# A change to a kernel

A Trainium2 kernel in Tile. Each change is traced through the code before it is run; then its result is given, and at the end why.

## The inputs

From the reference program:

~~~python
kernel_name = 'mk_macaron_d1_jaxref_r4_6a38c8'
~~~

The reference program's inputs, by name, type and shape:

~~~text
L0_attn_resid: float32 [2, 1024, 1024]
L0_attn_Wq: float32 [1024, 1024]
L0_attn_Wk: float32 [1024, 256]
L0_attn_Wv: float32 [1024, 256]
L0_attn_Wo: float32 [1024, 1024]
L0_ffn_gate_w: float32 [8, 1024]
L0_ffn_base_w: float32 [1024, 1024]
L0_ffn_base_b: float32 [1024]
L0_ffn_lora_A: float32 [8, 16, 1024]
L0_ffn_lora_B: float32 [8, 1024, 16]
~~~

## The kernel

This version passes the check below.

~~~python
from collections import deque
from contextlib import ExitStack
import concourse.bass as bass
import concourse.tile as tile
from concourse import mybir
from concourse.masks import make_identity
from concourse._compat import with_exitstack
FP = mybir.dt.float32
HP = mybir.dt.float16
I32 = mybir.dt.int32
AF = mybir.ActivationFunctionType
ALU = mybir.AluOpType
AX = mybir.AxisListType
B, T, D = 2, 1024, 1024
NH, NKV, DH, GRP = 32, 8, 32, 4
E, R = 8, 16
P = 128
KB = D // P
NT = B * T // P
TPB = T // P
EPS = 1e-5
XS = 1024.0
MROW = 32768.0
NEG = 57344.0
LATE = TPB
ATT = [t for t in range(NT) if t != LATE] + [LATE]
LOOK = [6, 6, 4, 4, 3, 3, 3, 3]
BATCH = 4
SKEW = 2
AHEAD = 5
NEARLY = 3
LOFF = 2
SB, LB = 3, 2
@with_exitstack
def kernel_body(
    ctx: ExitStack,
    tc: tile.TileContext,
    x_in: bass.AP,
    wb_in: bass.AP,
    a_in: bass.AP,
    g_in: bass.AP,
    lb_in: bass.AP,
    bias_in: bass.AP,
    wq_in: bass.AP,
    wk_in: bass.AP,
    wv_in: bass.AP,
    wo_in: bass.AP,
    cos_in: bass.AP,
    sin_in: bass.AP,
    out: bass.AP,
):
    nc = tc.nc
    xf = x_in.rearrange("b t d -> (b t) d")
    of = out.rearrange("b t d -> (b t) d")
    const = ctx.enter_context(tc.tile_pool(name="const", bufs=1))
    wres = ctx.enter_context(tc.tile_pool(name="wres", bufs=1))
    small = ctx.enter_context(tc.tile_pool(name="small", bufs=SB))
    xp = ctx.enter_context(tc.tile_pool(name="xp", bufs=5))
    fpool = ctx.enter_context(tc.tile_pool(name="f32", bufs=1))
    hlp = ctx.enter_context(tc.tile_pool(name="hl", bufs=2))
    tp = ctx.enter_context(tc.tile_pool(name="tp", bufs=5))
    dram = ctx.enter_context(tc.tile_pool(name="dram", bufs=1, space=bass.MemoryType.DRAM))
    p_dense = ctx.enter_context(tc.tile_pool(name="p_dense", bufs=2, space=bass.MemoryType.PSUM))
    p_misc = ctx.enter_context(tc.tile_pool(name="p_misc", bufs=1, space=bass.MemoryType.PSUM))
    rp = ctx.enter_context(tc.tile_pool(name="rp", bufs=1))
    stat = ctx.enter_context(tc.tile_pool(name="stat", bufs=1))
    p_s1 = ctx.enter_context(tc.tile_pool(name="p_s1", bufs=2, space=bass.MemoryType.PSUM))
    p_s2 = ctx.enter_context(tc.tile_pool(name="p_s2", bufs=2, space=bass.MemoryType.PSUM))
    p_av = ctx.enter_context(tc.tile_pool(name="p_av", bufs=1, space=bass.MemoryType.PSUM))
    ident = const.tile([P, P], FP)
    make_identity(nc, ident)
    negid = const.tile([P, P], HP)
    nc.gpsimd.tensor_scalar(negid, ident, NEG, 0.0, ALU.mult, ALU.add)
    cmask = const.tile([P, P], HP)
    nc.gpsimd.memset(cmask, 0.0)
    nc.gpsimd.affine_select(
        out=cmask, in_=cmask, compare_op=ALU.is_ge, fill=-NEG, base=0,
        pattern=[[-1, P]], channel_multiplier=1,
    )
    tri = const.tile([P, E, E], FP)
    nc.gpsimd.memset(tri, 1.0)
    nc.gpsimd.affine_select(
        out=tri, in_=tri, compare_op=ALU.is_gt, fill=0.0, base=0,
        pattern=[[1, E], [-1, E]], channel_multiplier=0,
    )
    mhalf = const.tile([P, 1], FP)
    nc.gpsimd.memset(mhalf, -0.5)
    half = const.tile([P, 1], FP)
    nc.gpsimd.memset(half, 0.5)
    ones = const.tile([P, DH], FP)
    nc.gpsimd.memset(ones, 1.0)
    cosT = const.tile([P, TPB, DH // 2], FP)
    sinT = const.tile([P, TPB, DH], FP)
    bb = const.tile([P, D], FP)
    qst = [stat.tile([P, NH, P], HP, name=f"qst{j}") for j in range(2)]
    kst = stat.tile([P, NKV, P], HP)
    kts = stat.tile([P, TPB + 1, NKV, P], HP)
    vas = stat.tile([P, TPB + 2, NKV, DH], FP)
    wss = [stat.tile([P, 2, KB // 2, 512], HP, name=f"ws{j}") for j in range(3)]
    nc.gpsimd.memset(kst[:, :, 3 * DH : 3 * DH + 2], -MROW)
    nc.gpsimd.memset(kst[:, :, 3 * DH + 2 :], 0.0)
    xts, Ts = {}, {}
    pinned = [True]
    def pin(ins):
        if pinned[0]:
            tc.keep_in_program_order(ins)
    late = {}
    def load_x(t):
        xt = xp.tile([P, D], FP, name="xt")
        pin(nc.sync.dma_start(out=xt, in_=late["x"] if t == LATE and late else xf[bass.ts(t, P), :]))
        xts[t] = xt
    load_x(0)
    wb = wres.tile([P, 2, 2, KB, 512], HP)
    ag = wres.tile([P, 2, KB, P + E], HP)
    lbh = wres.tile([P, D], HP)
    lbl = wres.tile([P, D], HP)
    wstr = dram.tile([5, 2, P, 2, KB // 2, 512], HP)
    HK = KB // 2
    S, INV = {}, {}
    stream = deque()
    stage_ctx = ExitStack()
    stg = stage_ctx.enter_context(tc.tile_pool(name="stg", bufs=1))
    junk = stg.tile([P, 1, HK, 512], HP, name="junk").to_broadcast([P, 2, HK, 512])
    def piece(slot, srcs, h, eng):
        if slot < 0:
            st = wss[slot].rearrange("p a k n -> p (a k n)").bitcast(FP)
            st = st.rearrange("p (k n) -> p k n", n=512)
        elif slot >= 3:
            st = (qst + [kts[:, HK : 2 * HK]])[slot - 3]
            st = st.rearrange("p k h c -> p (k h c)" if slot == 5 else "p h c -> p (h c)")
            st = st.bitcast(FP).rearrange("p (k n) -> p k n", n=512)
        else:
            st = stg.tile([P, HK, 512], FP, name=f"st{slot}")
        c = 0
        for src in srcs:
            n = src.shape[1]
            ins = eng.dma_start(
                out=st[:, :, c : c + n],
                in_=src[h * (D // 2) : (h + 1) * (D // 2), :].rearrange("(k p) n -> p k n", p=P),
            )
            pin(ins)
            c += n
        return st
    def squares(aps, junk):
        am = small.tile([P, 2], FP, name="am")
        for j, (ap, jk) in enumerate(zip(aps, junk)):
            nc.scalar.activation(jk, ap, AF.Square, accum_out=am[:, j : j + 1])
        return am
    def pow2(am, name, least=None):
        sq = small.tile([P, 1], FP, name="sq")
        nc.vector.tensor_tensor(sq, am[:, 0:1], am[:, 1:2], ALU.add)
        nc.vector.tensor_scalar(sq, sq, 2.0**-120, 2.0**120, ALU.max, ALU.min)
        every = p_s2.tile([P, GRP, P], FP, name="s2")[:, 0, :]
        nc.tensor.matmul(every, lhsT=sq.to_broadcast([P, P]), rhs=ident, start=True, stop=True)
        ar = small.tile([P, 1], FP, name="ar")
        nc.vector.tensor_reduce(ar, every, AX.X, ALU.max)
        nc.gpsimd.tensor_tensor(ar, ar, half, ALU.pow)
        e = small.tile([P, 1], FP, name="e")
        nc.vector.tensor_scalar(e.bitcast(I32), ar.bitcast(I32), 0x7F800000, None, ALU.bitwise_and)
        if least is not None:
            nc.vector.tensor_tensor(e, e, least, ALU.max)
        tag = "_".join(map(str, name))
        s = const.tile([P, 1], FP, name="s_" + tag)
        nc.vector.reciprocal(s, e)
        nc.vector.tensor_scalar(s, s, 16384.0, None, ALU.mult)
        inv = const.tile([P, 1], FP, name="i_" + tag)
        nc.gpsimd.tensor_scalar(inv, e, 1.0 / 16384.0, 0.0, ALU.mult, ALU.add)
        S[name], INV[name] = s, inv
    marks = {}
    def split(hi, lo, src, s, k):
        if k % 4 == 3:
            nc.gpsimd.tensor_scalar(hi, src, s, 0.0, ALU.mult, ALU.add)
        else:
            nc.scalar.activation(hi, src, AF.Copy, scale=s)
        nc.vector.scalar_tensor_tensor(lo, src, s, hi, ALU.mult, ALU.subtract)
    def base_squares(n, sts):
        return squares(sts, [wb[:, n, 0, h * HK : (h + 1) * HK, :] for h in range(2)])
    def prep_base(n, sts, am):
        least = const.tile([P, 1], FP, name=f"lb{n}")
        if n == 0:
            nc.vector.scalar_tensor_tensor(least, INV["a",], 2.0**32, INV["l",], ALU.mult, ALU.mult)
        else:
            nc.vector.tensor_scalar(least, INV["b", 0], 16384.0, None, ALU.mult)
        pow2(am, ("b", n), least)
        if n == 0:
            inva2 = const.tile([P, 1], FP)
            nc.vector.scalar_tensor_tensor(inva2, INV["a",], 2.0, INV["l",], ALU.mult, ALU.mult)
            nc.vector.tensor_tensor(inva2, inva2, S["b", 0], ALU.mult)
            S["inva2"] = inva2
        for k in range(KB):
            split(wb[:, n, 0, k, :], wb[:, n, 1, k, :], sts[k // HK][:, k % HK, :], S["b", n], k)
        u = const.tile([P, 1], FP, name=f"uf{n}")
        nc.gpsimd.tensor_scalar(u, INV["b", n], 0.5 / XS, 0.0, ALU.mult, ALU.add)
        S["uf", n] = u
    def prep_gate(sts):
        pow2(squares(sts, [ag[:, 0, h * HK : (h + 1) * HK, :] for h in range(2)]), ("a",))
        for h in range(2):
            k = slice(h * HK, (h + 1) * HK)
            split(ag[:, 0, k], ag[:, 1, k], sts[h], S["a",], 0)
        cg = const.tile([P, 1], FP)
        nc.gpsimd.tensor_scalar(cg, INV["a",], 1.0 / XS, 0.0, ALU.mult, ALU.add)
        S["cg"] = cg
    def prep_lora(st):
        c = const.tile([P, 2], FP, name="sl")
        nc.vector.tensor_copy(c[:, 0:1], S["l",])
        nc.vector.scalar_tensor_tensor(c[:, 1:2], INV["b", 0], S["l",], S["b", 1], ALU.mult, ALU.mult)
        for n in range(2):
            h, s = bass.ts(n, 512), c[:, n : n + 1]
            nc.scalar.activation(lbh[:, h], st[:, h], AF.Copy, scale=s)
            nc.vector.scalar_tensor_tensor(lbl[:, h], st[:, h], s, lbh[:, h], ALU.mult, ALU.subtract)
        nc.scalar.mul(bb, bb, 0.5)
    KV = [wk_in, wv_in]
    CHUNKS = {
        2: (KV, [(("k",), 0, 256), (("v",), 256, 512)]),
        0: ([wq_in[:, 0:512]], [(("q", 0), 0, 512)]),
        1: ([wq_in[:, 512:1024]], [(("q", 1), 0, 512)]),
        3: ([wo_in[:, 0:512]], [(("o", 0), 0, 512)]),
        4: ([wo_in[:, 512:1024]], [(("o", 1), 0, 512)]),
    }
    staged, written = {}, set()
    def stage(ci, h, slot, eng):
        staged[ci, h] = piece(slot, CHUNKS[ci][0], h, eng)
    kth = kts[:, 0:HK].rearrange("p k h c -> p (k h c)")
    kth = kth.rearrange("p (a k n) -> p a k n", a=2, n=512)
    vah = vas[:, 2:].rearrange("p t g d -> p (t g d)").bitcast(HP)
    vah = vah.rearrange("p (a k n) -> p a k n", a=2, n=512)
    outs = wss + [kth, vah]
    sums = {}
    def stream_squares(ci):
        if (ci, 0) not in staged or (ci, 1) not in staged or ci in sums:
            return
        sts = [staged[ci, h] for h in range(2)]
        sums[ci] = [
            squares([st[:, :, c0:c1] for st in sts], [junk[:, j, :, 0 : c1 - c0] for j in range(2)])
            for _, c0, c1 in CHUNKS[ci][1]
        ]
    def prep_stream(ci, slots, after, keep, nxt):
        parts = CHUNKS[ci][1]
        stream_squares(ci)
        sts = [staged.pop((ci, h)) for h in range(2)]
        yield
        yield
        for (name, c0, c1), am in zip(parts, sums.pop(ci)):
            pow2(am, name)
        yield
        for h in range(2):
            sp = outs[slots[h]]
            for k in range(HK):
                for name, c0, c1 in parts:
                    split(sp[:, 0, k, c0:c1], sp[:, 1, k, c0:c1], sts[h][:, k, c0:c1], S[name], k)
                if k == 1 and nxt is not None:
                    stream_squares(nxt)
                yield
            nc.scalar.dma_start(out=wstr[ci, h], in_=sp)
            if keep:
                stream.append((ci, sp))
            if after[h]:
                stage(*after[h], nc.sync)
            yield True
    def prep_rest():
        yield from prep_stream(2, (0, 1), [(1, 0, 0), (1, 1, 1)], True, 3)
        yield from prep_stream(3, (4, 3), [(4, 0, 2), (4, 1, 5)], False, 0)
        yield from prep_stream(0, (2, 0), [None, None], True, 1)
        for j in range(2):
            nc.gpsimd.memset(qst[j][:, :, 3 * DH :], 0.0)
        yield from prep_stream(1, (1, 2), [None, None], True, 4)
        yield from prep_stream(4, (0, 1), [None, None], False, None)
    def scales():
        for n in range(2):
            c = const.tile([P, 1], FP, name=f"cs{n}")
            nc.vector.scalar_tensor_tensor(
                c, INV["q", n], 2.0**26 / (DH**0.5), INV["k",], ALU.mult, ALU.mult
            )
            S["cs", n] = c
            u = const.tile([P, 1], FP, name=f"uo{n}")
            nc.vector.scalar_tensor_tensor(
                u, INV["v",], 1024.0, INV["o", n], ALU.mult, ALU.mult
            )
            S["uo", n] = u
    class Split:
        def __init__(self, n):
            self.hl = hlp.tile([P, 2 * D], HP, name="hl")
            self.tt = tp.tile([P, 2 * KB, P], HP, name="tt")
            self.n, self.done = n, 0
        def add(self, src, act=False):
            w, i = D // self.n, self.done
            src = src[:, i * w : (i + 1) * w]
            hi = self.hl[:, 2 * i * w : (2 * i + 1) * w]
            if act:
                nc.scalar.copy(hi, src)
            else:
                nc.gpsimd.tensor_scalar(hi, src, 1.0, 0.0, ALU.mult, ALU.add)
            nc.vector.tensor_tensor(self.hl[:, (2 * i + 1) * w : (2 * i + 2) * w], src, hi, ALU.subtract)
            m = 2 * KB // self.n
            pin(
                nc.sync.dma_start_transpose(
                    out=self.tt[:, i * m : (i + 1) * m, :], in_=self.hl[:, 2 * i * w : (2 * i + 2) * w]
                )
            )
            self.done += 1
        def high(self, k):
            m = KB // self.n
            return self.tt[:, k // m * 2 * m + k % m, :]
        def low(self, k):
            m = KB // self.n
            return self.tt[:, k // m * 2 * m + m + k % m, :]
    def layernorm(xt, act=False, n=1):
        st = small.tile([P, 2, 6], FP, name="bst")
        for c in range(2):
            nc.vector.bn_stats(st[:, c, :], xt[:, bass.ts(c, 512)])
        mv = small.tile([P, 2], FP, name="mv")
        nc.vector.bn_aggr(mv, st.rearrange("p a b -> p (a b)"))
        ve = small.tile([P, 1], FP, name="ve")
        nc.gpsimd.tensor_scalar(ve, mv[:, 1:2], EPS, None, ALU.add)
        r = small.tile([P, 1], FP, name="r")
        nc.gpsimd.tensor_tensor(r, ve, mhalf, ALU.pow)
        n1 = small.tile([P, 1], FP, name="n1")
        nc.vector.scalar_tensor_tensor(n1, ve, r, r, ALU.mult, ALU.mult)
        nc.vector.tensor_scalar(n1, n1, -0.5 * XS, 1.5 * XS, ALU.mult, ALU.add)
        rs = small.tile([P, 1], FP, name="rs")
        nc.vector.tensor_tensor(rs, n1, r, ALU.mult)
        nb = small.tile([P, 1], FP, name="nb")
        nc.vector.scalar_tensor_tensor(nb, mv[:, 0:1], -1.0, rs, ALU.mult, ALU.mult)
        xn = fpool.tile([P, D], FP, name="xn")
        sp = Split(n)
        for i in range(n):
            c = bass.ts(i, D // n)
            marks["xn"] = nc.scalar.activation(xn[:, c], xt[:, c], AF.Identity, bias=nb, scale=rs)
            sp.add(xn, act)
        return sp
    def dense(ps, tt, wsel, n=512, last=True):
        for k in range(KB):
            wh, wl = wsel(k)
            th, tl = tt.high(k), tt.low(k)
            nc.tensor.matmul(ps, lhsT=th, rhs=wh, start=(k == 0), stop=False)
            nc.tensor.matmul(ps, lhsT=th, rhs=wl, start=False, stop=False)
            nc.tensor.matmul(ps, lhsT=tl, rhs=wh, start=False, stop=(last and k == KB - 1))
            if k % 2 == 1:
                yield
    turn = [2]
    def prefetch(ci):
        for h in range(2):
            w = wss[turn[0] % 3]
            turn[0] += 1
            nc.sync.dma_start(out=w, in_=wstr[ci, h])
            stream.append((ci, w))
    order = deque()
    def dense_streamed(ps, tt, ci):
        halves = []
        for h in range(2):
            c, w = stream.popleft()
            assert c == ci
            halves.append(w)
        def wsel(k):
            w = halves[k // (KB // 2)]
            return w[:, 0, k % (KB // 2), :], w[:, 1, k % (KB // 2), :]
        yield from dense(ps, tt, wsel)
        if order:
            prefetch(order.popleft())
    def ffn(xt, tt, done):
        psa = p_misc.tile([P, 512], FP, name="misc")
        yield from dense(psa[:, 0 : P + E], tt, lambda k: (ag[:, 0, k, :], ag[:, 1, k, :]))
        for n in range(2):
            c = bass.ts(n, 512)
            nc.gpsimd.tensor_tensor(xt[:, c], xt[:, c], bb[:, c], ALU.add)
        lg = small.tile([P, E], FP, name="lg")
        nc.scalar.activation(lg, psa[:, P : P + E], AF.Copy, scale=S["cg"])
        nv = small.tile([P, 1], FP, name="nv")
        nc.vector.tensor_reduce(nv, lg, AX.X, ALU.max, negate=True)
        ex = small.tile([P, E], FP, name="ex")
        nc.scalar.activation(ex, lg, AF.Exp, bias=nv)
        fe = lg.unsqueeze(1).to_broadcast([P, E, E])
        ee = lg.unsqueeze(2).to_broadcast([P, E, E])
        lw = small.tile([P, E, R], FP, name="lw", bufs=1)
        gt, eq = lw[:, :, 0:E], lw[:, :, E : 2 * E]
        nc.vector.tensor_tensor(gt, fe, ee, ALU.is_gt)
        nc.vector.tensor_tensor(eq, fe, ee, ALU.is_equal)
        nc.vector.tensor_tensor(eq, eq, tri, ALU.mult)
        nc.vector.tensor_tensor(gt, gt, eq, ALU.add)
        rk = small.tile([P, E], FP, name="rk")
        nc.vector.tensor_reduce(rk, gt, AX.X, ALU.add)
        nc.vector.scalar_tensor_tensor(ex, rk, 1.5, ex, ALU.is_lt, ALU.mult)
        sm = small.tile([P, 1], FP, name="sm")
        nc.vector.tensor_reduce(sm, ex, AX.X, ALU.add)
        nc.vector.reciprocal(sm, sm)
        nc.vector.tensor_scalar(ex, ex, sm, S["inva2"], ALU.mult, ALU.mult)
        nc.vector.tensor_tensor(
            lw, psa[:, 0:P].rearrange("p (e r) -> p e r", r=R),
            ex.unsqueeze(2).to_broadcast([P, E, R]), ALU.mult,
        )
        yield True
        psb = [None, None]
        lh = ll = None
        for n in range(2):
            ps = p_dense.tile([P, 512], FP, name="pd")
            psb[n] = ps
            yield from dense(
                ps, tt, lambda k: (wb[:, n, 0, k, :], wb[:, n, 1, k, :]), last=False
            )
            if n == 0:
                pst = p_misc.tile([P, 512], FP, name="misc")
                nc.tensor.transpose(pst[:, 0:P], lw.rearrange("p e r -> p (e r)"), ident)
                lh = small.tile([P, P], HP, name="lh", bufs=LB)
                ll = small.tile([P, P], HP, name="ll", bufs=LB)
                nc.scalar.copy(lh, pst[:, 0:P])
                nc.vector.tensor_tensor(ll, pst[:, 0:P], lh, ALU.subtract)
                yield
            c = bass.ts(n, 512)
            nc.tensor.matmul(ps, lhsT=lh, rhs=lbh[:, c], start=False, stop=False)
            nc.tensor.matmul(ps, lhsT=lh, rhs=lbl[:, c], start=False, stop=False)
            nc.tensor.matmul(ps, lhsT=ll, rhs=lbh[:, c], start=False, stop=True)
            nc.vector.scalar_tensor_tensor(xt[:, c], ps, S["uf", n], xt[:, c], ALU.mult, ALU.add)
            done(n)
            if n == 0:
                yield True
    def stage_a1(t):
        tt = layernorm(xts[t], t < 2)
        yield
        def done(n):
            if n == 1:
                Ts["x2", t] = layernorm(xts[t])
                if t == LATE:
                    late["x"] = dram.tile([P, D], FP, name="xlate")
                    nc.sync.dma_start(out=late["x"], in_=xts.pop(t))
        yield from ffn(xts[t], tt, done)
        yield True
    def rope(ps, n, nh, i):
        qs = rp.tile([P, 16, DH], FP, name="qs")[:, 0:nh, :]
        nc.scalar.activation(qs, ps.rearrange("p (h d) -> p h d", d=DH), AF.Copy, scale=2.0**-23)
        t1 = rp.tile([P, 16, DH], FP, name="t1")[:, 0:nh, :]
        t2 = rp.tile([P, 16, DH], FP, name="t2")[:, 0:nh, :]
        H = DH // 2
        nc.vector.tensor_tensor(
            t1.rearrange("p h (a d) -> p (h a) d", a=2),
            qs.rearrange("p h (a d) -> p (h a) d", a=2),
            cosT[:, i, :].unsqueeze(1).to_broadcast([P, 2 * nh, H]), ALU.mult,
        )
        nc.gpsimd.tensor_tensor(
            t2[:, :, 0:H], qs[:, :, H:DH],
            sinT[:, i, 0:H].unsqueeze(1).to_broadcast([P, nh, H]), ALU.mult,
        )
        nc.gpsimd.tensor_tensor(
            t2[:, :, H:DH], qs[:, :, 0:H],
            sinT[:, i, H:DH].unsqueeze(1).to_broadcast([P, nh, H]), ALU.mult,
        )
        nc.vector.tensor_tensor(t1, t1, t2, ALU.add)
        return t1
    KT, VA, QS, CTX, CT = {}, {}, {}, {}, {}
    def kv_out(t, ps):
        i = t % TPB
        k1 = rope(ps[:, 0:256], 256, NKV, i)
        va = vas[:, t % (TPB + 2)]
        nc.scalar.activation(
            va, ps[:, 256:512].rearrange("p (g d) -> p g d", d=DH), AF.Copy, scale=2.0**-20
        )
        VA[t] = va
        ks = kst
        nc.scalar.copy(ks[:, :, 0:DH], k1)
        nc.vector.tensor_tensor(ks[:, :, DH : 2 * DH], k1, ks[:, :, 0:DH], ALU.subtract)
        nc.vector.tensor_copy(ks[:, :, 2 * DH : 3 * DH], ks[:, :, 0:DH])
        kt = kts[:, (t + TPB) % (TPB + 1)]
        nc.sync.dma_start_transpose(out=kt, in_=ks.rearrange("p g c -> p (g c)"))
        KT[t] = kt
    def q_out(t, n, ps):
        qs = QS[t] = qst[t % 2]
        q1 = rope(ps, 512, 16, t % TPB)
        h = slice(n * 16, n * 16 + 16)
        nc.scalar.copy(qs[:, h, 0:DH], q1)
        nc.vector.tensor_tensor(qs[:, h, 2 * DH : 3 * DH], q1, qs[:, h, 0:DH], ALU.subtract)
        nc.vector.tensor_copy(qs[:, h, DH : 2 * DH], qs[:, h, 0:DH])
        ready[t] = n + 1
        if t == LATE and n == 1:
            late["q"] = dram.tile([P, NH, P], HP, name="qlate")
            nc.sync.dma_start(out=late["q"], in_=qs)
    def stage_a2(t):
        tt = Ts.pop(("x2", t))
        for ci in (2, 0, 1):
            ps = p_dense.tile([P, 512], FP, name="pd")
            yield from dense_streamed(ps, tt, ci)
            if ci == 2:
                kv_out(t, ps)
            else:
                q_out(t, ci, ps)
            yield True
    def first_a2(ts):
        tts = [Ts.pop(("x2", t)) for t in ts]
        for ci in (2, 0, 1):
            pss = [p_dense.tile([P, 512], FP, name="pd") for t in ts]
            for h in range(2):
                c, w = stream.popleft()
                assert c == ci
                for tt, ps in zip(tts, pss):
                    for k in range(HK):
                        kk = h * HK + k
                        th, tl = tt.high(kk), tt.low(kk)
                        nc.tensor.matmul(ps, lhsT=th, rhs=w[:, 0, k, :], start=(kk == 0), stop=False)
                        nc.tensor.matmul(ps, lhsT=th, rhs=w[:, 1, k, :], start=False, stop=False)
                        nc.tensor.matmul(ps, lhsT=tl, rhs=w[:, 0, k, :], start=False, stop=(kk == KB - 1))
                yield
            for t, ps in zip(ts, pss):
                if ci == 2:
                    kv_out(t, ps)
                else:
                    q_out(t, ci, ps)
    def qt_load(t, g):
        q = qtp.tile([P, GRP, P], HP, name="qt")
        nc.sync.dma_start_transpose(
            out=q, in_=QS[t][:, g * GRP : (g + 1) * GRP, :].rearrange("p h c -> p (h c)")
        )
        return q
    def unit_s1(t, g):
        b0 = t - t % TPB
        L = t - b0 + 1
        q = Ts.pop(("q1", (t, g)))
        mx = small.tile([P, TPB, GRP], FP, name="mx")
        for j in reversed(range(L)):
            ps = p_s1.tile([P, GRP, P], FP, name="s1")
            diag = j == L - 1
            off = diag and L > LOFF
            pem = diag and not off
            for h in range(GRP):
                nc.tensor.matmul(
                    ps[:, h, :], lhsT=q[0 : 3 * DH, h, :], rhs=KT[b0 + j][0 : 3 * DH, g, :],
                    start=(not pem or h == 0), stop=not pem,
                )
            if pem:
                nc.tensor.matmul(
                    ps, lhsT=negid, rhs=cmask.unsqueeze(1).to_broadcast([P, GRP, P]),
                    start=False, stop=True,
                )
            if off:
                sm = pp.tile([P, GRP, P], FP, name="sm", bufs=1)
                nc.scalar.copy(sm, ps)
                nc.gpsimd.affine_select(
                    out=sm, in_=sm, compare_op=ALU.is_ge, fill=-3.0e38, base=0,
                    pattern=[[0, GRP], [-1, P]], channel_multiplier=1,
                )
                ps = sm
            nc.vector.tensor_reduce(mx[:, j, :], ps, AX.X, ALU.max)
            yield
        if L > 1:
            m = small.tile([P, GRP], FP, name="m4")
            nc.vector.tensor_reduce(m, mx[:, 0:L, :].rearrange("p j h -> p h j"), AX.X, ALU.max)
        else:
            m = mx[:, 0, :]
        hs = slice(g * GRP, (g + 1) * GRP)
        mh = QS[t][:, hs, 3 * DH]
        ml = QS[t][:, hs, 3 * DH + 1]
        nc.vector.tensor_scalar(mh, m, 1.0 / MROW, None, ALU.mult)
        nc.vector.scalar_tensor_tensor(ml, m, 1.0 / MROW, mh, ALU.mult, ALU.subtract)
        Ts["q2", t, g] = qt_load(t, g)
    pend = deque()
    ready = {}
    avt = [None]
    class Context:
        def __init__(self):
            self.tt = tp.tile([P, 2 * KB, P], HP, name="tt")
        def high(self, k):
            return self.tt[:, k, :]
        def low(self, k):
            return self.tt[:, KB + k, :]
    def av_batch():
        t, g, L, us = pend.popleft()
        if us[0][0] == 0:
            avt[0] = p_av.tile([P, 2, P], FP, name="av")
        av = avt[0]
        prev = None
        for n, (j, p32) in enumerate(reversed(us)):
            for i, w in enumerate((VA[t - t % TPB + j][:, g, :], ones)):
                for h in range(GRP):
                    rows = slice(h * DH, (h + 1) * DH)
                    with ExitStack() as st:
                        if prev is not None:
                            st.enter_context(tc.high_priority())
                            st.enter_context(tc.issue_after(prev.ins))
                        prev = nc.tensor.matmul(
                            av[rows, i, :], lhsT=w, rhs=p32[:, h, :],
                            start=(us[0][0] == 0 and n == 0 and i == 0), stop=(us[-1][0] == L - 1 and n == len(us) - 1),
                            skip_group_check=True, tile_position=(0, h * DH),
                        )
        if us[-1][0] == L - 1:
            o = pp.tile([P, 2, P], FP, name="o", bufs=2)
            nc.scalar.copy(o, av)
            rc = pp.tile([P, P], FP, name="rc", bufs=1)
            nc.vector.reciprocal(rc, o[:, 1, :])
            if t not in CTX:
                CTX[t] = Context()
            c = CTX[t]
            o2 = pp.tile([P, P], FP, name="o2", bufs=2)
            nc.vector.tensor_tensor(o2, o[:, 0, :], rc, ALU.mult)
            nc.scalar.copy(c.high(g), o2)
            nc.gpsimd.tensor_tensor(c.low(g), o2, c.high(g), ALU.subtract)
            if g == NKV - 1:
                CT[t] = CTX.pop(t)
    def av_add(t, g, j, L, p32):
        if not pend or len(pend[-1][3]) == BATCH or pend[-1][0:2] != (t, g):
            pend.append((t, g, L, []))
        pend[-1][3].append((j, p32))
        after = 0
        while len(pend) > 1:
            after = sum(len(b[3]) for b in list(pend)[1:])
            if after < SKEW:
                break
            av_batch()
    s2_ins = []
    def behind(g, n):
        while True:
            if len(s2_ins) > n:
                with tc.issue_after(s2_ins[-1 - n]):
                    v = next(g, 0)
            else:
                v = next(g, 0)
            if v == 0:
                return
            yield v
    def unit_s2(t, g):
        b0 = t - t % TPB
        L = t - b0 + 1
        q = Ts.pop(("q2", t, g))
        cs = S["cs", g // 4]
        for j in range(L):
            ps = p_s2.tile([P, GRP, P], FP, name="s2")
            ins = nc.tensor.matmul(
                ps.rearrange("p h k -> p (h k)"), lhsT=KT[b0 + j][:, g, :],
                rhs=q.rearrange("p h k -> p (h k)"), start=True, stop=True,
            )
            s2_ins.append(ins.ins)
            p32 = pp.tile([P, GRP, P], FP, name="p32", bufs=8)
            nc.scalar.activation(p32, ps, AF.Exp, scale=cs)
            if j == L - 1:
                nc.gpsimd.affine_select(
                    out=p32, in_=p32, compare_op=ALU.is_ge, fill=0.0, base=0,
                    pattern=[[0, GRP], [1, P]], channel_multiplier=-1,
                )
            av_add(t, g, j, L, p32)
            yield
    def stage_c1(t):
        while t not in CT:
            av_batch()
        tt = CT.pop(t)
        xt = xts[t]
        for n in range(2):
            ps = p_dense.tile([P, 512], FP, name="pd")
            yield from dense_streamed(ps, tt, 3 + n)
            c = bass.ts(n, 512)
            nc.vector.scalar_tensor_tensor(xt[:, c], ps, S["uo", n], xt[:, c], ALU.mult, ALU.add)
            if n == 0:
                yield True
        Ts["x3", t] = layernorm(xt)
        yield True
    def stage_c2(t):
        xt = xts[t]
        def done(n):
            if t == LATE:
                c = bass.ts(n, 512)
                nc.sync.dma_start(out=of[bass.ts(t, P), c], in_=xt[:, c])
            elif n == 1:
                nc.sync.dma_start(out=of[bass.ts(t, P), :], in_=xt)
        yield from ffn(xt, Ts.pop(("x3", t)), done)
        xts.pop(t)
        for u in {LATE - 1: (t + 5, t + 6), NT - 5: (LATE,), LATE: ()}.get(t, (t + 5,)):
            if u < NT:
                load_x(u)
        yield True
    def roundrobin(gens):
        gens = list(gens)
        while gens:
            for g in list(gens):
                try:
                    next(g)
                    yield
                except StopIteration:
                    gens.remove(g)
    agst = wss[0].rearrange("p a k n -> p (a k n)").bitcast(FP)
    agst = agst.rearrange("p (a k n) -> p a k n", a=2, n=256)[:, :, :, 0 : P + E]
    for h in range(2):
        for src, c in ((a_in, slice(0, P)), (g_in, slice(P, P + E))):
            pin(
                nc.sync.dma_start(
                    out=agst[:, h, :, c],
                    in_=src[h * (D // 2) : (h + 1) * (D // 2), :].rearrange("(k p) n -> p k n", p=P),
                )
            )
    gst = [agst[:, h] for h in range(2)]
    lst = xp.tile([P, D], FP, name="xt")
    pin(nc.sync.dma_start(out=lst, in_=lb_in))
    b0 = [piece(h - 2, [wb_in[:, 0:512]], h, nc.sync) for h in range(2)]
    load_x(1)
    a1 = [stage_a1(t) for t in range(4)]
    next(a1[0])
    with tc.issue_after(marks["xn"].ins):
        b1 = [piece(3 + h, [wb_in[:, 512:1024]], h, nc.scalar) for h in range(2)]
        stage(2, 0, 0, nc.scalar)
        stage(2, 1, 1, nc.scalar)
    prep_gate(gst)
    am = base_squares(0, b0)
    pow2(squares([lst[:, bass.ts(h, 512)] for h in range(2)], [lbh[:, bass.ts(h, 512)] for h in range(2)]), ("l",))
    prep_base(0, b0, am)
    load_x(2)
    am = base_squares(1, b1)
    next(a1[1])
    pin(nc.sync.dma_start(out=bb, in_=bias_in.partition_broadcast(P)))
    prep_base(1, b1, am)
    prep_lora(lst)
    stage(3, 0, 2, nc.sync)
    stage(3, 1, 5, nc.sync)
    stage(0, 0, 3, nc.sync)
    stage(0, 1, 4, nc.sync)
    next(a1[2])
    pin(nc.sync.dma_start(out=cosT, in_=cos_in.rearrange("(i p) d -> p i d", p=P)))
    pin(nc.sync.dma_start(out=sinT, in_=sin_in.rearrange("(i p) d -> p i d", p=P)))
    load_x(3)
    load_x(4)
    pinned[0] = False
    pr = prep_rest()
    def chunk(g):
        for end in g:
            yield
            if end:
                return
    START = (0, 0, 0, 1, 1, 1, 2, 2, 2, "f", "f", 3, "f", 3, "f", 3, "f", "f")
    f2 = None
    for t in START:
        if t == "f":
            f2 = f2 or first_a2([0, 1])
            while not stream:
                next(pr)
            next(f2)
            continue
        for _ in chunk(a1[t]):
            if len(stream) < 3:
                next(pr, None)
    for _ in f2:
        pass
    for _ in pr:
        pass
    scales()
    stage_ctx.close()
    qtp = ctx.enter_context(tc.tile_pool(name="qt", bufs=5, reuse_waits="tile"))
    pp = ctx.enter_context(tc.tile_pool(name="pp", bufs=2, reuse_waits="tile"))
    units = [(t, g) for t in ATT for g in range(NKV)]
    gens = {}
    def flush(_):
        while pend:
            av_batch()
        yield True
    STAGES = {"a1": stage_a1, "a2": stage_a2, "c1": stage_c1, "c2": stage_c2, "av": flush}
    SIZE = {"a1": 5.3, "a2": 5, "c1": 5.5, "c2": 5.3, "av": 0}
    def chunks(p):
        for key in p:
            if key not in gens:
                gens[key] = STAGES[key[0]](key[1])
            for end in gens[key]:
                yield
                if end:
                    break
    NORMAL = "c2 c2 c2 a2 c1 a2 a1 c1 a2 a1 a1"
    SEQS = {
        2: "a2 c2 c2 c2 c1 c1 a2 a2",
        LATE: "c2 c2 c2 av a1 a2 a1 c1 a2 c1 a2 a1",
        LATE + 1: "c2 c2 a2 a2 a1 a1 a1 a2 c2",
        LATE + 2: "a2 c1 a2 a1 c1 a2 a1 a1",
        NT - 2: "c2 c2 a2 c1 a2 c1 a2",
        NT - 1: "c2- c2 c1 c2 c1 c2",
    }
    def plan(s):
        if s == 0:
            return [("a1", 4)] * 3
        if s == NT:
            return (
                [("c2", NT - 2)] * 2 + [("av", s)] + [("c1", NT - 1)] * 2
                + [("c2", NT - 2)] * 1 + [("c1", LATE)] * 2
                + [("c2", NT - 1)] * 3 + [("c2", LATE)] * 3
            )
        tile = {
            "a2": s + 1 if 2 <= s + 1 < NT else None,
            "a1": s + 2 if 5 <= s + 2 < NT else None,
            "c1": s - 1 if s - 1 != LATE else None,
            "c2": s - 2 if s >= 2 else None,
            "c2-": s - 3,
            "c2+": s - 1,
            "av": s,
        }
        return [(k[:2], tile[k]) for k in SEQS.get(s, NORMAL).split() if tile[k] is not None]
    plans = [plan(s) for s in range(NT + 1)]
    for p in plans:
        left = {}
        for k, t in p:
            if k in ("a2", "c1"):
                order.append(left.setdefault((k, t), [2, 0, 1] if k == "a2" else [3, 4]).pop(0))
    def qt1(u):
        if u < len(units):
            Ts["q1", units[u]] = qt_load(*units[u])
    maxima = [0]
    def look(u):
        while maxima[0] < min(u, len(units)):
            v = maxima[0]
            maxima[0] += 1
            if v + 1 < u or u % (LATE * NKV):
                qt1(v + 1)
            yield from unit_s1(*units[v])
    def step(s):
        p = plans[s]
        for k, t in p:
            if k == "a1" and t in xts and (k, t) not in gens:
                gens[k, t] = stage_a1(t)
                next(gens[k, t])
        npieces = sum(SIZE[k] for k, _ in p)
        dn = behind(chunks(p), 3 * AHEAD if s < NEARLY else AHEAD)
        if s == LATE:
            t = ATT[s]
            while ready.get(t, 0) < 1:
                next(dn)
            u = s * NKV
            qt1(u)
            for _ in look(u + LOOK[t % TPB]):
                next(dn, None)
                next(dn, None)
            for _ in dn:
                pass
            return
        t = s if s < NT else LATE
        pos = ATT.index(t) * NKV
        if s == NT:
            npieces = 8
        nslots = (t % TPB + 1) * NKV
        done = 0
        slot = 0
        for g in range(NKV):
            u = pos + g + 1 + LOOK[t % TPB]
            if s == LATE - 1:
                u = min(u, LATE * NKV)
            if s == NT - 1 and g == 3:
                QS[LATE] = qst[LATE % 2]
                nc.sync.dma_start(out=QS[LATE], in_=late["q"])
            if u < len(units) and units[u][0] != t and s < NT - 1:
                while s != LATE - 1 and ready.get(units[u][0], 0) < (1 if units[u][1] < 4 else 2):
                    next(dn)
                    done += 1
            s1 = look(u)
            for _ in unit_s2(t, g):
                next(s1, None)
                slot += 1
                while done < npieces * slot / nslots:
                    next(dn, None)
                    done += 1
            for _ in s1:
                pass
        for _ in dn:
            pass
    prefetch(order.popleft())
    qt1(0)
    for _ in look(LOOK[0]):
        pass
    for s in range(NT + 1):
        step(s)
_OUTS = [((2, 1024, 1024), "float32")]
def _rope_tables():
    import math
    import numpy as np
    f = np.float32
    idx = np.arange(0, DH, 2, dtype=f) / f(DH)
    freq = f(1.0 / (2.0 * math.pi)) * np.power(f(500000.0), -idx, dtype=f)
    factor, lo, hi, l0 = 32.0, 1.0, 4.0, 2048
    scaled = np.where(freq < f(lo / l0), freq / f(factor), freq)
    smooth = np.clip((f(l0) * freq - f(lo)) / f(hi - lo), f(0.0), f(1.0))
    mid = (f(1.0) - smooth) * (freq / f(factor)) + smooth * freq
    freq = np.where((freq >= f(lo / l0)) & (freq <= f(hi / l0)), mid, scaled)
    phase = (f(2.0 * math.pi) * np.arange(T, dtype=f))[:, None] * freq[None, :]
    cos, sin = np.cos(phase), np.sin(phase)
    return (
        np.ascontiguousarray(cos.astype(f)),
        np.ascontiguousarray(np.concatenate([-sin, sin], axis=-1).astype(f)),
    )
def kernel(**inputs):
    import numpy as _np
    import concourse.bacc as _bacc
    import concourse.tile as _tile
    from concourse import mybir as _mybir
    from concourse.bass_utils import run_bass_kernel_spmd as _run
    cos, sin = _rope_tables()
    lay = {
        "x": inputs["L0_attn_resid"],
        "wb": inputs["L0_ffn_base_w"].T,
        "la": inputs["L0_ffn_lora_A"].reshape(E * R, D).T,
        "gw": inputs["L0_ffn_gate_w"].T,
        "lb": inputs["L0_ffn_lora_B"].transpose(0, 2, 1).reshape(E * R, D),
        "bias": inputs["L0_ffn_base_b"],
        "wq": inputs["L0_attn_Wq"],
        "wk": inputs["L0_attn_Wk"],
        "wv": inputs["L0_attn_Wv"],
        "wo": inputs["L0_attn_Wo"],
        "cos": cos,
        "sin": sin,
    }
    nc = _bacc.Bacc("TRN2", target_bir_lowering=False, num_devices=1)
    arrays, args = {}, []
    for name, a in lay.items():
        a = _np.ascontiguousarray(a)
        arrays[f"in_{name}_dram"] = a
        args.append(nc.dram_tensor(f"in_{name}_dram", a.shape, _mybir.dt.from_np(a.dtype), kind="ExternalInput").ap())
    for i, (shape, dtype) in enumerate(_OUTS):
        dt = _mybir.dt.from_np(_np.dtype(dtype))
        args.append(nc.dram_tensor(f"out_{i}_dram", shape, dt, kind="ExternalOutput").ap())
    with _tile.TileContext(nc, schedule_with_timeline_sim=True) as tc:
        kernel_body(tc, *args)
    r = _run(nc, [arrays], core_ids=[0])
    got = tuple(r.results[0][f"out_{i}_dram"] for i in range(len(_OUTS)))
    return got[0]
~~~

## The check

Each version is built for the chip and then run in the instruction-level simulator with its race detector on. The run must end, and the outputs must be finite and agree with the reference within bounds. A version can fail by a data race, a semaphore race, a deadlock, NaN or inf, wrong values, a read of memory that it has not written, or a refusal by the build. The simulator fills memory that was never written with NaN and refuses most reads of bytes that still belong to an earlier tile. Tile gives a tile its slot at its first write; tiles of one tag take their slots in the order in which the code first writes them, while other ready work may be reordered; a deadlock over slots is found when the kernel is built.

## Change 1, to the kernel above

~~~diff
--- before.py
+++ after.py
@@ -671,6 +671,11 @@
                     yield
                 except StopIteration:
                     gens.remove(g)
+    def chunk(g):
+        for end in g:
+            yield
+            if end:
+                return
     agst = wss[0].rearrange("p a k n -> p (a k n)").bitcast(FP)
     agst = agst.rearrange("p (a k n) -> p a k n", a=2, n=256)[:, :, :, 0 : P + E]
     for h in range(2):
@@ -697,6 +702,8 @@
     pow2(squares([lst[:, bass.ts(h, 512)] for h in range(2)], [lbh[:, bass.ts(h, 512)] for h in range(2)]), ("l",))
     prep_base(0, b0, am)
     load_x(2)
+    for _ in chunk(a1[0]):
+        pass
     am = base_squares(1, b1)
     next(a1[1])
     pin(nc.sync.dma_start(out=bb, in_=bias_in.partition_broadcast(P)))
@@ -713,12 +720,7 @@
     load_x(4)
     pinned[0] = False
     pr = prep_rest()
-    def chunk(g):
-        for end in g:
-            yield
-            if end:
-                return
-    START = (0, 0, 0, 1, 1, 1, 2, 2, 2, "f", "f", 3, "f", 3, "f", 3, "f", "f")
+    START = (0, 0, 1, 1, 1, 2, 2, 2, "f", "f", 3, "f", 3, "f", 3, "f", "f")
     f2 = None
     for t in START:
         if t == "f":
~~~

### Trace

1. The hunks, in order.
 - Hunk 1 defines `chunk` earlier; the text is the same.
 - Hunk 2 inserts `for _ in chunk(a1[0]): pass` after `load_x(2)`, before `base_squares(1, b1)` and `next(a1[1])`. It touches p_misc "misc", small tags (lg, nv, ex, lw, rk, sm), `xts[0]`, `bb`, `ag`, and `S["cg"]`, `S["inva2"]`.
 - Hunk 3 removes the old `chunk` and one `0` from START.

2. What the moved chunk runs. `a1[0]` already stands at its first `yield` in `stage_a1`, after `layernorm(xts[0], True)`. Resuming enters `ffn`: p_misc tile, `dense(psa[:, 0:P+E], ...)` with 8 k values and a bare `yield` at each odd k (4 yields of None). Then come the two adds `xt[:, c] + bb[:, c]`, the gate arithmetic, lw, and `yield True`. `chunk` yields once and returns on True. So the whole gate part of tile 0 is traced here.

3. Do `S["cg"]` and `S["inva2"]` exist? `prep_gate(gst)` sets "cg"; `prep_base(0, b0, am)` sets "inva2". Both are called before the insertion. `ag` is written by the split in `prep_gate`. `tri` and `ident` are constants. These names close.

4. Who writes `bb` before the read? `bb = const.tile([P, D], FP)` is allocated without a write. Its first write is `pin(nc.sync.dma_start(out=bb, in_=bias_in.partition_broadcast(P)))`, which stands after `next(a1[1])`, hence after the inserted loop. `prep_lora` then ends with `nc.scalar.mul(bb, bb, 0.5)`, later still. Inside the inserted chunk, `nc.gpsimd.tensor_tensor(xt[:, c], xt[:, c], bb[:, c], ALU.add)` is traced for n = 0, 1 on tile 0. In the version before, the first chunk of `a1[0]` ran in START, after the DMA and the halving.

5. Could the tracker order the read after the later DMA? Dependencies follow the access history in program order: a read traced before the write gives a write-after-read edge, so the DMA waits for the add. The read therefore comes first on every schedule. At this point bb has no writer at all.

6. Does any other line write bb earlier, or does ffn skip the add? A search of the printed text finds `bb` in the allocation, in prep_lora's mul, in ffn's add and in the DMA. No memset covers it. The add in ffn has no condition. Nothing closes the question: the read meets memory never written.

7. How would it appear? Tile gives a slot at the first write; bb has none when the add is traced, so the build may refuse a read of an unallocated tile, or the simulator reads NaN-filled bytes. Both are the reading of memory never written. If the read were let through, NaN would go into `xts[0]`, through `done` into layernorm and the output. If the bytes were finite, the bias would be wrong for tile 0. The first event is the unwritten read.

8. The remaining places: small tags. Before, the first chunk of tile 0 followed the layernorms of tiles 1 and 2; now it precedes them. `lw` has bufs=1 and is consumed by the transpose in the next chunk of a1[0]. Between, `next(a1[1])` and `next(a1[2])` only call layernorm, which uses bst, mv, ve, r, n1, rs, nb; the squares use am, sq, ar, e. No other lw or misc is written before tile 0's second chunk, so neither single slot is stolen.

9. p_misc: `psa` takes its one slot, and its last read is the tensor_tensor into lw. The next "misc" tile is `pst` in tile 0's second chunk, which depends on lw; no cycle there. The matmuls' `start=(k == 0)` covers the bank in one group.

10. START: three `0`s become two. A generator of a1[0] has three chunks: gate, n = 0, n = 1 (the `yield True` after n == 0, the final one in stage_a1). One runs early, two in START; the count holds. One fewer interleaved `next(pr, None)` set is made (five yields), yet START's `"f"` branch has `while not stream: next(pr)`, so the streamed weights still arrive first.

11. Is `lbh` disturbed by the move? It is junk output for the squares and is rewritten by prep_lora; the early chunk reads neither lbh nor wb. That is untouched.

12. Weighing: the one fault is the read of `bb` by gpsimd ahead of its only load. It is certain on every schedule, since trace order fixes the read before the DMA. NaN in the output and wrong bias would be consequences. The forecast is a failure by a read of memory not yet written, with a NaN report the nearest alternative.

Verdict before the run: it reads memory that it has not written, or goes out of bounds (chance of passing: 2 in 100).

### Result

The version read memory that it had not written, or went out of bounds.

~~~text
RuntimeError: Attempt to read data for sbuf tensor bb_122 (id: 15) accessed memory that's uninitialized
~~~

## Trying a fix

Steps 4 to 6 found it: `bb_122` (id 15) in the message is the `bb` that tile 0's early gate chunk adds. Repair must put the bias load and its halving, `nc.scalar.mul(bb, bb, 0.5)`, ahead of that chunk; moving the load alone would leave tile 0 an unhalved bias.

~~~diff
--- before.py
+++ after.py
@@ -209,5 +209,4 @@
             nc.scalar.activation(lbh[:, h], st[:, h], AF.Copy, scale=s)
             nc.vector.scalar_tensor_tensor(lbl[:, h], st[:, h], s, lbh[:, h], ALU.mult, ALU.subtract)
-        nc.scalar.mul(bb, bb, 0.5)
     KV = [wk_in, wv_in]
     CHUNKS = {
@@ -703,9 +702,10 @@
     prep_base(0, b0, am)
     load_x(2)
+    pin(nc.sync.dma_start(out=bb, in_=bias_in.partition_broadcast(P)))
+    nc.scalar.mul(bb, bb, 0.5)
     for _ in chunk(a1[0]):
         pass
     am = base_squares(1, b1)
     next(a1[1])
-    pin(nc.sync.dma_start(out=bb, in_=bias_in.partition_broadcast(P)))
     prep_base(1, b1, am)
     prep_lora(lst)
~~~

Load, halving and add are now traced in that order, with one halving. The load waits on no later work, so its new pinned place closes no cycle. With 43 yields instead of 48 before the first `"f"`, `pr` still gets the 34 calls that bring `stream` to three entries, so the staging reuse of `kts` and `qst` keeps its order. A scheduling or slot surprise is the remaining, small risk. Chance of passing: 91 in 100.

The patched version passed the check.

The run confirms that load and halving together, traced ahead of the early chunk, satisfy the check; the patched version was not run on a chip. It does not prove either move necessary alone. The patch cures the fault and keeps the early gate chunk and the shortened START. It gives up only the later places of the load and the halving; the printed code shows no other place to mend.

## Why change 1 failed

The deciding rule comes from the code and from Tile's dependency tracking: a read traced before any write has no producer to wait for, and a later load can only be ordered after it. Until the change, START's position after `prep_lora` protected the add. A chip would be harmed too (not run): the add would put leftover SBUF bytes into tile 0 in place of half the bias.

The trace in hindsight. The forecast of the failure was right. Step 4 decided it by setting the traced add against the later DMA, step 5 ruled out reordering, and step 6 found no earlier writer. Step 7 left open whether the build or the simulator would object; the run stopped on the uninitialized SBUF read, so NaN in the output and a wrong bias were not observed.

Step 10 is false in one count: five fewer yields do not mean five fewer calls of `next(pr, None)`. The guard `if len(stream) < 3` stops at 34 calls before the first `"f"`, both with 48 yields and with 43. Its conclusion holds. The patched version, which keeps the early chunk and the shortened START, supports steps 8 and 9 on tags and the misc bank.

To carry over. When a generator's chunk is pulled earlier in a setup sequence, list every tile it reads and confirm that each write whose result it needs, the load and any in-place scaling included, is traced before the new position.
